# Storing the second normalisation in the first one's buffer, with the row copies, slot placement and query fold reordered in the pipelined pair loop

A Trainium2 kernel in raw Bass, reviewed for correctness before it was run.

## The reference

~~~python
import numpy as np
import jax
import jax.numpy as jnp
def _softmax(x, axis=-1):
    return jax.nn.softmax(x, axis=axis)
def _gelu(x):
    return jax.nn.gelu(x, approximate=True)
def _silu(x):
    return jax.nn.silu(x)
def _sigmoid(x):
    return jax.nn.sigmoid(x)
def _layernorm(x, axis=-1, eps=1e-05):
    m = jnp.mean(x, axis=axis, keepdims=True)
    v = jnp.var(x, axis=axis, keepdims=True)
    return (x - m) / jnp.sqrt(v + eps)
def _scatter_add(tgt, idx, src, axis=0):
    return tgt.at[idx].add(src)
def _segment_sum(src, seg, n):
    return jax.ops.segment_sum(src, seg, n)
kernel_name = 'mk_early_fusion_d1_tok_img256_r4_bab89b'
def setup_inputs(seed: int=0):
    np.random.seed(seed)
    _w = jnp.asarray
    def _rec_inputs():
        import jax
        import jax.numpy as jnp
        _rk = jax.random.key(seed)
        x = 7.57192e-06 + 1.00007 * jax.random.normal(jax.random.fold_in(_rk, 1), (16, 3, 224, 224), jnp.float32)
        txt = 0.00191194 + 0.0219993 * jax.random.normal(jax.random.fold_in(_rk, 2), (16, 512, 64), jnp.float32)
        return (x, txt)
    x, txt = _rec_inputs()
    def _L0_tok_setup():
        import jax, jax.numpy as jnp
        import numpy as np
        import math
        GRID = 28
        NUM_PATCHES = GRID * GRID
        PATCH = 8
        IN_CH = 3
        HIDDEN = 64
        BATCH = 64
        def build_grid_edges():
            edges = []
            for i in range(GRID):
                for j in range(GRID):
                    cur = i * GRID + j
                    if j < GRID - 1:
                        edges.append([cur, cur + 1])
                    if i < GRID - 1:
                        edges.append([cur, cur + GRID])
            e = np.asarray(edges, dtype=np.int32).T
            e = np.concatenate([e, e[::-1]], axis=1)
            return jnp.asarray(e)
        def sin_positional_encoding(n, d):
            pos = jnp.arange(n, dtype=jnp.float32)[:, None]
            div = jnp.exp(jnp.arange(0, d, 2, dtype=jnp.float32) * (-math.log(10000.0) / d))
            pe = jnp.zeros((n, d), dtype=jnp.float32)
            pe = pe.at[:, 0::2].set(jnp.sin(pos * div))
            pe = pe.at[:, 1::2].set(jnp.cos(pos * div))
            return pe
        key = jax.random.key(seed)
        ks = jax.random.split(key, 8)
        s = 0.02
        return {'x': jax.random.normal(ks[0], (BATCH, IN_CH, 224, 224), dtype=jnp.float32), 'W_embed': jax.random.normal(ks[1], (IN_CH * PATCH * PATCH, HIDDEN), dtype=jnp.float32) * s, 'b_embed': jax.random.normal(ks[2], (HIDDEN,), dtype=jnp.float32) * s, 'W_gcn': jax.random.normal(ks[3], (3, HIDDEN, HIDDEN), dtype=jnp.float32) * s, 'b_gcn': jax.random.normal(ks[4], (3, HIDDEN), dtype=jnp.float32) * s, 'W_out': jax.random.normal(ks[5], (HIDDEN, 64), dtype=jnp.float32) * s, 'b_out': jax.random.normal(ks[6], (64,), dtype=jnp.float32) * s, 'edge_index': build_grid_edges()}
    _L0_tok_all = _L0_tok_setup()
    _L0_tok_in = {k: v for k, v in _L0_tok_all.items() if k in ('W_embed', 'b_embed', 'W_gcn', 'b_gcn', 'W_out', 'b_out', 'edge_index')}
    del _L0_tok_all
    def _L0_attn_setup():
        import jax, jax.numpy as jnp
        import numpy as np
        import math
        PI = math.pi
        def _encode_phase(x, w1, b1, w2, b2):
            h = jnp.tanh(jnp.einsum('bld,ed->ble', x, w1) + b1)
            return jnp.tanh(jnp.einsum('bld,kd->blk', h, w2) + b2) * PI
        key = jax.random.key(seed)
        ks = jax.random.split(key, 12)
        B, L, D, K = (2, 512, 64, 32)
        s = 0.02
        return {'x': jax.random.normal(ks[0], (B, L, D), dtype=jnp.float32), 'kw1': jax.random.normal(ks[1], (D, D), dtype=jnp.float32) * s, 'kb1': jnp.zeros((D,), dtype=jnp.float32), 'kw2': jax.random.normal(ks[2], (K, D), dtype=jnp.float32) * s, 'kb2': jnp.zeros((K,), dtype=jnp.float32), 'qw1': jax.random.normal(ks[3], (D, D), dtype=jnp.float32) * s, 'qb1': jnp.zeros((D,), dtype=jnp.float32), 'qw2': jax.random.normal(ks[4], (K, D), dtype=jnp.float32) * s, 'qb2': jnp.zeros((K,), dtype=jnp.float32), 'vw': jax.random.normal(ks[5], (D, D), dtype=jnp.float32) * s, 'vb': jnp.zeros((D,), dtype=jnp.float32)}
    _L0_attn_all = _L0_attn_setup()
    _L0_attn_in = {k: v for k, v in _L0_attn_all.items() if k in ('kw1', 'kb1', 'kw2', 'kb2', 'qw1', 'qb1', 'qw2', 'qb2', 'vw', 'vb')}
    del _L0_attn_all
    def _L0_ffn_setup():
        import math
        import jax, jax.numpy as jnp
        import numpy as np
        CAPACITY_FACTOR = 1.25
        key = jax.random.key(seed)
        ks = jax.random.split(key, 5)
        B, L, D, F, E = (8, 2048, 64, 256, 8)
        h = jax.random.normal(ks[0], (B, L, D), dtype=jnp.float32)
        gate_w = jax.random.normal(ks[1], (D, E), dtype=jnp.float32) * 0.02
        gate_b = jnp.zeros((E,), dtype=jnp.float32)
        w1 = jax.random.normal(ks[2], (E, D, F), dtype=jnp.float32) * (1.0 / math.sqrt(D))
        b1 = jnp.zeros((E, F), dtype=jnp.float32)
        w2 = jax.random.normal(ks[3], (E, F, D), dtype=jnp.float32) * (1.0 / math.sqrt(F))
        b2 = jnp.zeros((E, D), dtype=jnp.float32)
        return {'h': h, 'gate_w': gate_w, 'gate_b': gate_b, 'w1': w1, 'b1': b1, 'w2': w2, 'b2': b2}
    _L0_ffn_all = _L0_ffn_setup()
    _L0_ffn_in = {k: v for k, v in _L0_ffn_all.items() if k in ('gate_w', 'gate_b', 'w1', 'b1', 'w2', 'b2')}
    del _L0_ffn_all
    return {'x': x, 'txt': txt, 'L0_tok_W_embed': _L0_tok_in['W_embed'], 'L0_tok_b_embed': _L0_tok_in['b_embed'], 'L0_tok_W_gcn': _L0_tok_in['W_gcn'], 'L0_tok_b_gcn': _L0_tok_in['b_gcn'], 'L0_tok_W_out': _L0_tok_in['W_out'], 'L0_tok_b_out': _L0_tok_in['b_out'], 'L0_tok_edge_index': _L0_tok_in['edge_index'], 'L0_attn_kw1': _L0_attn_in['kw1'], 'L0_attn_kb1': _L0_attn_in['kb1'], 'L0_attn_kw2': _L0_attn_in['kw2'], 'L0_attn_kb2': _L0_attn_in['kb2'], 'L0_attn_qw1': _L0_attn_in['qw1'], 'L0_attn_qb1': _L0_attn_in['qb1'], 'L0_attn_qw2': _L0_attn_in['qw2'], 'L0_attn_qb2': _L0_attn_in['qb2'], 'L0_attn_vw': _L0_attn_in['vw'], 'L0_attn_vb': _L0_attn_in['vb'], 'L0_ffn_gate_w': _L0_ffn_in['gate_w'], 'L0_ffn_gate_b': _L0_ffn_in['gate_b'], 'L0_ffn_w1': _L0_ffn_in['w1'], 'L0_ffn_b1': _L0_ffn_in['b1'], 'L0_ffn_w2': _L0_ffn_in['w2'], 'L0_ffn_b2': _L0_ffn_in['b2']}
def reference(x, txt, L0_tok_W_embed, L0_tok_b_embed, L0_tok_W_gcn, L0_tok_b_gcn, L0_tok_W_out, L0_tok_b_out, L0_tok_edge_index, L0_attn_kw1, L0_attn_kb1, L0_attn_kw2, L0_attn_kb2, L0_attn_qw1, L0_attn_qb1, L0_attn_qw2, L0_attn_qb2, L0_attn_vw, L0_attn_vb, L0_ffn_gate_w, L0_ffn_gate_b, L0_ffn_w1, L0_ffn_b1, L0_ffn_w2, L0_ffn_b2):
    import jax
    import jax.numpy as jnp
    def _L0_tok_ref(x, W_embed, b_embed, W_gcn, b_gcn, W_out, b_out, edge_index):
        import jax, jax.numpy as jnp
        import numpy as np
        import math
        GRID = 28
        NUM_PATCHES = GRID * GRID
        PATCH = 8
        IN_CH = 3
        HIDDEN = 64
        BATCH = 64
        def build_grid_edges():
            edges = []
            for i in range(GRID):
                for j in range(GRID):
                    cur = i * GRID + j
                    if j < GRID - 1:
                        edges.append([cur, cur + 1])
                    if i < GRID - 1:
                        edges.append([cur, cur + GRID])
            e = np.asarray(edges, dtype=np.int32).T
            e = np.concatenate([e, e[::-1]], axis=1)
            return jnp.asarray(e)
        def sin_positional_encoding(n, d):
            pos = jnp.arange(n, dtype=jnp.float32)[:, None]
            div = jnp.exp(jnp.arange(0, d, 2, dtype=jnp.float32) * (-math.log(10000.0) / d))
            pe = jnp.zeros((n, d), dtype=jnp.float32)
            pe = pe.at[:, 0::2].set(jnp.sin(pos * div))
            pe = pe.at[:, 1::2].set(jnp.cos(pos * div))
            return pe
        B = x.shape[0]
        N = NUM_PATCHES
        p = x.reshape(B, IN_CH, GRID, PATCH, GRID, PATCH)
        p = p.transpose(0, 2, 4, 1, 3, 5).reshape(B, N, IN_CH * PATCH * PATCH)
        h = p @ W_embed + b_embed + sin_positional_encoding(N, HIDDEN)[None]
        src, dst = (edge_index[0], edge_index[1])
        deg = jnp.zeros((N,), dtype=h.dtype).at[dst].add(1.0) + 1.0
        dinv = deg ** (-0.5)
        enorm = (dinv[src] * dinv[dst])[None, :, None]
        snorm = (1.0 / deg)[None, :, None]
        for i in range(3):
            hw = h @ W_gcn[i]
            agg = hw * snorm
            agg = agg.at[:, dst].add(hw[:, src] * enorm)
            h = jax.nn.relu(agg + b_gcn[i])
        return h @ W_out + b_out
    def _L0_attn_ref(x, kw1, kb1, kw2, kb2, qw1, qb1, qw2, qb2, vw, vb):
        import jax, jax.numpy as jnp
        import numpy as np
        import math
        PI = math.pi
        def _encode_phase(x, w1, b1, w2, b2):
            h = jnp.tanh(jnp.einsum('bld,ed->ble', x, w1) + b1)
            return jnp.tanh(jnp.einsum('bld,kd->blk', h, w2) + b2) * PI
        B, L, D = x.shape
        key_phase = _encode_phase(x, kw1, kb1, kw2, kb2)
        query_phase = _encode_phase(x, qw1, qb1, qw2, qb2)
        K = key_phase.shape[-1]
        value = jnp.einsum('bld,ed->ble', x, vw) + vb
        cos_k = jnp.cos(key_phase)[..., None]
        sin_k = jnp.sin(key_phase)[..., None]
        v_exp = value[:, :, None, :]
        mem_real = jnp.cumsum(cos_k * v_exp, axis=1)
        mem_imag = jnp.cumsum(sin_k * v_exp, axis=1)
        cos_q = jnp.cos(query_phase)[..., None]
        sin_q = jnp.sin(query_phase)[..., None]
        retrieved = jnp.sum(mem_real * cos_q + mem_imag * sin_q, axis=2)
        positions = jnp.arange(1, L + 1, dtype=x.dtype)
        norm = jnp.sqrt(positions * K)[None, :, None]
        return retrieved / norm
    def _L0_ffn_ref(h, gate_w, gate_b, w1, b1, w2, b2):
        import math
        import jax, jax.numpy as jnp
        import numpy as np
        CAPACITY_FACTOR = 1.25
        B, L, D = h.shape
        E = gate_w.shape[1]
        T = B * L
        C = max(1, math.ceil(CAPACITY_FACTOR * T / E))
        x = h.reshape(T, D)
        logits = x @ gate_w + gate_b
        probs = jax.nn.softmax(logits, axis=-1)
        idx = jnp.argmax(probs, axis=-1)
        prb = jnp.take_along_axis(probs, idx[:, None], axis=1)[:, 0]
        one_hot = jax.nn.one_hot(idx, E, dtype=jnp.float32)
        pos = (jnp.cumsum(one_hot, axis=0) * one_hot).sum(-1).astype(jnp.int32) - 1
        kept = pos < C
        pos_safe = jnp.where(kept, pos, C)
        buf = jnp.zeros((E, C, D), dtype=h.dtype).at[idx, pos_safe].set(x, mode='drop')
        hmid = jax.nn.relu(jnp.einsum('ecd,edf->ecf', buf, w1) + b1[:, None, :])
        ybuf = jnp.einsum('ecf,efd->ecd', hmid, w2) + b2[:, None, :]
        pos_g = jnp.minimum(pos, C - 1)
        y_tok = ybuf[idx, pos_g] * (prb * kept)[:, None]
        y = y_tok.reshape(B, L, D)
        y = jnp.nan_to_num(y, nan=0.0, posinf=10000.0, neginf=-10000.0)
        return y
    h = _L0_tok_ref(x, L0_tok_W_embed, L0_tok_b_embed, L0_tok_W_gcn, L0_tok_b_gcn, L0_tok_W_out, L0_tok_b_out, L0_tok_edge_index)
    h = jnp.concatenate([h, txt], axis=1)
    h = h + _L0_attn_ref(_layernorm(h, axis=-1), L0_attn_kw1, L0_attn_kb1, L0_attn_kw2, L0_attn_kb2, L0_attn_qw1, L0_attn_qb1, L0_attn_qw2, L0_attn_qb2, L0_attn_vw, L0_attn_vb)
    h = h + _L0_ffn_ref(_layernorm(h, axis=-1), L0_ffn_gate_w, L0_ffn_gate_b, L0_ffn_w1, L0_ffn_b1, L0_ffn_w2, L0_ffn_b2)
    return h
_drawn_inputs = setup_inputs
def setup_inputs(seed=0):
    import zlib
    import numpy as np
    out = dict(_drawn_inputs(seed))
    spreads = {'L0_attn_kb1': (0.0, 0.8),
     'L0_attn_kb2': (0.0, 0.1),
     'L0_attn_qb1': (0.0, 0.8),
     'L0_attn_qb2': (0.0, 0.1),
     'L0_attn_vb': (0.0, 0.1),
     'L0_ffn_gate_b': (0.0, 0.8),
     'L0_ffn_b1': (0.0, 0.8),
     'L0_ffn_b2': (0.0, 2.0)}
    factors = {'x': 8.0,
     'txt': 5.263,
     'L0_tok_W_embed': 8.0,
     'L0_tok_b_embed': 8.0,
     'L0_tok_W_gcn': 4.24,
     'L0_attn_kw1': 8.0,
     'L0_attn_kw2': 8.0,
     'L0_attn_qw1': 8.0,
     'L0_attn_qw2': 8.0,
     'L0_ffn_gate_w': 8.0,
     'L0_ffn_w1': 8.0,
     'L0_ffn_w2': 8.0}
    for name, (base, spread) in spreads.items():
        noise = np.random.default_rng([zlib.crc32(name.encode()), seed]).standard_normal(out[name].shape)
        drawn = base * np.exp(spread * noise) if base else spread * noise
        out[name] = jnp.asarray(drawn.astype(out[name].dtype))
    for name, factor in factors.items():
        out[name] = (out[name] * factor).astype(out[name].dtype)
    return out
~~~

## The kernel before

This version passed the check below.

Parts that the change does not touch are left out, as marked.

~~~python
import concourse.bass as bass
from concourse import mybir
from contextlib import ExitStack
F32 = mybir.dt.float32
F16 = mybir.dt.float16
I32 = mybir.dt.int32
ALU = mybir.AluOpType
ACT = mybir.ActivationFunctionType
AX = mybir.AxisListType
P = 128
BATCH = 16
PAIRS = BATCH // 2
D = 64
GRID = 28
PATCH = 8
CHANNELS = 3
SIDE = GRID * PATCH
NODES = GRID * GRID
TEXT = 512
L = NODES + TEXT
EDGES = 2 * 2 * GRID * (GRID - 1)
LAYERS = 3
PHASES = 32
EXPERTS = 8
HIDDEN = 256
TOKENS = BATCH * L
CAPACITY = -(-5 * TOKENS // (4 * EXPERTS))
LN_EPS = 1e-5
RSQRT_SEED = float(0x5F3759DF)
PI = 3.141592653589793
NODE_CHUNK, NODE_CHUNKS = 112, NODES // 112
TEXT_CHUNK, TEXT_CHUNKS = 128, TEXT // 128
CHUNKS = NODE_CHUNKS + TEXT_CHUNKS
ROWS = 2 * CHUNKS
GROUPS = [(0, 4, 112, 0), (4, 7, 112, 448), (7, 11, 128, 784)]
SCORE_FILLS = [(0, 1), (2, 3), (4, 5), (6,), (7, 8), (9, 10)]
EDGE_P = 126
EDGE_CHUNKS = EDGES // EDGE_P
EDGE_UNROLL = 4
ROW = 132
ROW_H, ROW_PRB, ROW_TOK = D, 2 * D, 2 * D + 1
NOWHERE = 1 << 20
TILE = 120
TILES = CAPACITY // TILE
STEP_TILES = 3
STEPS = TILES // STEP_TILES
STEP_COLS = STEP_TILES * TILE
EXPERT_PAIRS = EXPERTS // 2
SLOTS = 3
TURNS = STEPS // SLOTS
TOK_USES = ["embed", "hw0", "agg0", "hw1", "agg1", "hw2", "agg2", "out"]
ATT_USES = ["xnT", "q1", "k1", "v", "q2", "k2", "xn2T", "kT", "kv", "out"]
WEIGHT_LOADS = 12 + 2 * (LAYERS + 4 + 4 + 1 + 6 + 4 + 3)
ZEROED = 6
BASE = {0: 8 * PAIRS, 1: 8 * PAIRS, 2: 10 * PAIRS, 3: 10 * PAIRS, 4: 10 * PAIRS, 5: 3 * PAIRS, 7: 2 * PAIRS}
LOOP_STEPS = 125
FFN_LOOP_STEPS = 21
_widths = [("ident", P), ("causal", P), ("position", NODES), ("nodes", NODES), ("rnorm", CHUNKS),
           ("expert_less_8", EXPERTS), ("slot_base", EXPERTS), ("carry", EXPERTS * ROWS), ("token", ROWS),
           ("fold", 1), ("sin_scale", 1), ("sin_bias", 1), ("block_start", NODE_CHUNKS)]
CONST = {}
_at = 0
# ... lines 63 to 65 left out
CONST_COLS = _at
# ... lines 67 to 70 left out
def later(step, k):
    ep, i, u = step
    i, u = i + (u + k) // SLOTS, (u + k) % SLOTS
    if isinstance(i, int) and i >= TURNS:
        ep, i = ep + 1, i - TURNS
    return (ep, i, u) if ep < EXPERT_PAIRS else None
# ... lines 77 to 92 left out
def build(nc, d):
    ctx = ExitStack()
    with ctx:
        def sb(name, shape, dt=F32):
            return ctx.enter_context(nc.sbuf_tensor("sb_" + name, shape, dt))
        def sem(name):
            return ctx.enter_context(nc.semaphore(name))
        slots = nc.dram_tensor("expert_slots", [EXPERTS * CAPACITY, ROW], F32, kind="Internal").ap()
# ... lines 101 to 116 left out
        gate_b = sb("gate_b", [P, 2, EXPERTS])
        b2_row = sb("b2_row", [P, EXPERTS, D])
        w1 = sb("w1", [P, EXPERT_PAIRS, 2, HIDDEN])
        w2 = sb("w2", [P, EXPERTS, 2, P])
        adj = sb("adj", [NODE_CHUNK, NODE_CHUNKS, NODES])
        pos_b = sb("pos_b", [P, NODES])
        image = sb("image", [96, GRID, SIDE])
        hT = sb("hT", [P, NODES])
        hw = sb("hw", [NODE_CHUNK, NODE_CHUNKS, P])
        h0 = sb("h0", [P, CHUNKS, 2, D])
        xn = sb("xn", [P, CHUNKS, 2, D])
        xnT = sb("xnT", [P, L])
        h1q, h1k = sb("h1q", [P, L]), sb("h1k", [P, L])
        tq, tk = sb("tq", [P, L]), sb("tk", [P, L])
        phq, phk = sb("phq", [P, L]), sb("phk", [P, L])
        phq_pad = sb("phq_pad", [P, 2, L])
        phk_tok = sb("phk_tok", [P, CHUNKS, P])
        xn2 = phk_tok
        v_pad = sb("v_pad", [P, CHUNKS, 4, D])
        state = sb("state", [P, CHUNKS, P])
        h1 = sb("h1", [P, ROWS, D])
        masked = sb("masked", [P, 3, 4, P])
        rows = sb("rows", [P, ROWS, ROW])
        small = sb("small", [P, 24, ROWS])
        stats = sb("stats", [P, ROWS, 6])
        route = sb("route", [P, 8, ROWS * EXPERTS])
        onehot16 = sb("onehot16", [P, ROWS * EXPERTS], F16)
        base = sb("base", [P, EXPERTS])
        slot_idx = sb("slot_idx", [P, ROWS], I32)
        far_edges = sb("far_edges", [1, 1], I32)
        near_sum = sb("near_sum", [NODE_CHUNK, NODE_CHUNKS])
        far_sum = sb("far_sum", [NODE_CHUNK, NODE_CHUNKS + 1])
        junk = [sb(f"junk{i}", [P, 1]) for i in range(2)]
        nodes16 = hT[:, 0:NODES // 2].bitcast(F16)
        ident16 = sb("ident16", [P, P], F16)
# ... lines 152 to 155 left out
        hot_dst = v_pad[:, :, :, :].rearrange("p a b c -> p (a b c)")[:, 0:EDGE_UNROLL * NODES // 4].bitcast(F16)\
            .rearrange("p (u n) -> p u n", u=EDGE_UNROLL)
        self_loop = [rows[0:NODE_CHUNK, :, :].rearrange("p a b -> p (a b)")[:, 1372 * k:1372 * k + 1372].bitcast(F16)
                     .rearrange("p (s n) -> p s n", s=NODE_CHUNKS) for k in range(2)]
        diag = phk_tok[0:NODE_CHUNK, 0:NODE_CHUNKS, 0:NODE_CHUNK]
        blank = image[:, :, :].rearrange("p a b -> p (a b)")[0:60, 0:27 * ROW].rearrange("p (n r) -> p n r", r=ROW)
        def flat(t, p, n):
# ... lines 163 to 167 left out
        expert_rows = [flat(state, TILE, CHUNKS * P)[:, 408 * u:408 * u + 408]
                       .rearrange("p (v n r) -> p v n r", v=2, r=ROW - D) for u in range(SLOTS)]
        xT = [t[:, 0:STEP_COLS] for t in (xnT, h1q, h1k)]
        mid = [flat(t, P, 4 * STEP_COLS).rearrange("p (v h n) -> p v h n", v=2, h=2) for t in (phq_pad, v_pad, masked)]
        y_work = [flat(t, TILE, 2 * STEP_TILES * D).rearrange("p (v n d) -> p v n d", v=2, d=D)
                  for t in (tq, tk, phq, phk)]
        y_out = [flat(h0, TILE, CHUNKS * P)[:, 384 * u:384 * u + 384].rearrange("p (v n d) -> p v n d", v=2, d=D)
                 for u in range(SLOTS)]
        y_token = [sb(f"y_token{u}", [TILE, 2 * STEP_TILES], I32) for u in range(SLOTS)]
        TB, HB, YB = 7, [0, 1, 2, 3], [4, 5]
        bank = [ctx.enter_context(nc.psum_tensor(f"bank{i}", [P, 512], F32)) for i in range(8)]
        A, X, S, R = [0, 1], [2, 3, 4], [5, 6], 7
# ... lines 180 to 190 left out
        dve_steps = sem("dve_steps")
        hot_ready = sem("hot_ready")
        hot_used = sem("hot_used")
        self_ready = sem("self_ready")
        counts_drained = sem("counts_drained")
        degree_filled = sem("degree_filled")
        diag_ready = sem("diag_ready")
        dinv_filled = sem("dinv_filled")
        far_ready, far_filled, far_known = sem("far_ready"), sem("far_filled"), sem("far_known")
        adj_ready = sem("adj_ready")
        xn_ready = sem("xn_ready")
        folded = sem("folded")
        phq_ready = sem("phq_ready")
        phk_ready = sem("phk_ready")
        phq_padded = sem("phq_padded")
        xn2_ready = sem("xn2_ready")
        h0_kept = sem("h0_kept")
        h1_in_rows = sem("h1_in_rows")
        shifted_ready = sem("shifted_ready")
        exp_ready = sem("exp_ready")
        onehot_ready = sem("onehot_ready")
        slots_ready = sem("slots_ready")
        rows_scattered = sem("rows_scattered")
        h1_written = sem("h1_written")
        rows_free = sem("rows_free")
        expert_xn_loaded = [sem(f"expert_xn_loaded{u}") for u in range(SLOTS)]
        rows_loaded = [sem(f"rows_loaded{u}") for u in range(SLOTS)]
        y_ready = sem("y_ready")
        y_scattered = [sem(f"y_scattered{u}") for u in range(SLOTS)]
        pool_steps = sem("pool_steps")
        pool_waits, dve_waits = sem("pool_waits"), sem("dve_waits")
        block = ctx.enter_context(nc.Block())
        def att_fill(q, use):
            if use == "xn2T":
                if isinstance(q, int) and q == PAIRS - 1:
                    return PAIRS * len(ATT_USES) - 1
                return (q + 1) * len(ATT_USES) + ATT_USES.index(use) - 1
            at = ATT_USES.index(use)
            if at > ATT_USES.index("xn2T") or not (isinstance(q, int) and q == 0):
                at -= 1
            return q * len(ATT_USES) + at
        def att_filled(eng, q, use, g):
            eng.wait_ge(filled[X[g]], att_fill(q, use) + 1)
        def att_free(eng, q, use, g):
# ... lines 235 to 255 left out
        HALVES = [(0, 4, 0, 448), (4, 7, 448, 336)]
        @block.sync
        def _(sp):
# ... lines 259 to 303 left out
            def load_image(p):
                for s in range(2):
                    for b in range(2):
                        for c in range(CHANNELS):
                            row = 48 * s + 24 * b + 8 * c
                            src = d["x"][bass.ds(p * 2 + b, 1), c].rearrange("o (g i) w -> i (o g) w", i=PATCH)
                            sp.dma_start(image[row:row + PATCH, :, 0:SIDE - s], src[:, :, s:SIDE])\
                                .then_inc(image_loaded, 16)
            def load_text(p):
                for b in range(2):
                    src = d["txt"][bass.ds(p * 2 + b, 1)].rearrange("o (t p) d -> p (o t) d", p=TEXT_CHUNK)
                    sp.dma_start(h0[:, NODE_CHUNKS:, b, :], src).then_inc(text_loaded, 16)
            def store_h1(q):
                for b in range(2):
                    dst = d["out"][bass.ds(q * 2 + b, 1)]
                    src = rows[:, :, ROW_H:ROW_H + D].rearrange("p (c b) d -> p c b d", b=2)[:, :, b, :]
                    sp.dma_start(dst[:, 0:NODES].rearrange("o (c p) d -> p (o c) d", p=NODE_CHUNK),
                                 src[0:NODE_CHUNK, 0:NODE_CHUNKS]).then_inc(h1_written, 16)
                    sp.dma_start(dst[:, NODES:L].rearrange("o (c p) d -> p (o c) d", p=TEXT_CHUNK),
                                 src[:, NODE_CHUNKS:]).then_inc(h1_written, 16)
            load_image(0)
            sp.wait_ge(zeroed, 2)
# ... lines 326 to 328 left out
            def turn(p, r):
                if not (isinstance(p, int) and p == PAIRS - 1):
                    sp.wait_ge(filled[A[1]], p * len(TOK_USES) + 1)
                    load_image(p + 1)
                sp.wait_ge(h0_kept, p)
                load_text(p)
                if r is not None:
                    sp.wait_ge(slots_ready, r + 1)
                    sp.wait_ge(h1_in_rows, r + 1)
                    store_h1(r)
            turn(1, None)
# ... lines 340 to 342 left out
            for r in (PAIRS - 2, PAIRS - 1):
                sp.wait_ge(slots_ready, r + 1)
                sp.wait_ge(h1_in_rows, r + 1)
                store_h1(r)
            sp.wait_ge(rows_scattered, PAIRS * ROWS * 16)
            def expert_tiles(step, v):
                ep, i, u = step
                e = 2 * ep + v
                src = slots[e * CAPACITY:(e + 1) * CAPACITY, :].rearrange("(p n) r -> p n r", p=TILE)
                return src[:, bass.ds((i * SLOTS + u) * STEP_TILES, STEP_TILES), :]
            def load_xn(step):
                for v in range(2):
# ... lines 355 to 382 left out
        def _(pool):
# ... lines 384 to 392 left out
            pool.memset(state[:, :, :].rearrange("p a b -> p (a b)"), 0.0).then_inc(zeroed, 1)
            pool.wait_ge(hot_used, 2 * EDGE_CHUNKS)
            pool.memset(phq_pad[:, :, :].rearrange("p a b -> p (a b)"), 0.0).then_inc(zeroed, 1)
            pool.memset(v_pad[:, :, :, :].rearrange("p a b c -> p (a b c)"), 0.0).then_inc(zeroed, 1)
            pool.memset(rows[:, :, :].rearrange("p a b -> p (a b)"), 0.0).then_inc(zeroed, 1)
            def pad_queries(q):
                for g, (c0, c1, n, t0) in enumerate(GROUPS):
                    w = (c1 - c0) * n
                    wait_apart(pool, phq_ready, 3 * q + g + 1, pool_waits)
                    for b in range(2):
                        half = slice(b * D, b * D + D)
                        ins = pool.tensor_scalar(phq_pad[half, b, t0:t0 + w], phq[half, t0:t0 + w], 1.0, 0.0,
                                                 ALU.mult, ALU.add)
                        ins.then_inc(phq_padded, 1)
                wait_apart(pool, phq_padded, 6 * q + 6, pool_waits)
            def scatter_rows(q):
                pool.wait_ge(slots_ready, q + 1)
                wait_apart(pool, h1_in_rows, q + 1, pool_waits)
                for r in range(ROWS):
                    n = tokens_in(r // 2)
                    pool.indirect_dma_start(
                        slots, bass.IndirectOffsetOnAxis(ap=slot_idx[0:n, r:r + 1], axis=0), rows[0:n, r, :], None,
                        bounds_check=EXPERTS * CAPACITY - 1, oob_is_err=False).then_inc(rows_scattered, 16)
            pool.wait_ge(zeroed, ZEROED)
            pool.wait_ge(blank_written, 2 * 16 * EXPERTS)
            pool.sem_inc(rows_free, 1)
            def route_rows(r):
                scatter_rows(r)
                pool.wait_ge(rows_scattered, (r + 1) * ROWS * 16)
                pool.wait_ge(h1_written, (r + 1) * 4 * 16)
                pool.sem_inc(rows_free, 1)
            pad_queries(0)
            with pool.Fori(1, PAIRS) as q:
                pad_queries(q)
                route_rows(q - 1)
            route_rows(PAIRS - 1)
            pool.wait_ge(h1_written, PAIRS * 4 * 16)
            with pool.Fori(0, EXPERT_PAIRS * TURNS) as m:
                for u in range(SLOTS):
                    wait_apart(pool, y_ready, m * SLOTS + u + 1, pool_waits)
                    for v in range(2):
                        for n in range(STEP_TILES):
# ... lines 435 to 442 left out
        def _(act):
            def copy_tok_hw(p, l):
                for h, (s0, s1, _, _) in enumerate(HALVES):
                    tok_filled(act, p, f"hw{l}", h)
                    act.activation(hw[:, s0:s1, :],
                                   bank[A[h]][0:NODE_CHUNK, 0:(s1 - s0) * P].rearrange("p (s n) -> p s n", n=P),
                                   ACT.Copy).then_inc(drained[A[h]], 1)
            def att_columns(q, use, dst, func, col):
                for g, (c0, c1, n, t0) in enumerate(GROUPS):
                    w = (c1 - c0) * n
                    att_filled(act, q, use, g)
                    b = {} if col is None else {"bias": bias[:, col:col + 1]}
                    act.activation(dst[:, t0:t0 + w], bank[X[g]][:, 0:w], func, **b).then_inc(drained[X[g]], 1)
            def sines(q, src, dst, first, ready):
                for g, (c0, c1, n, t0) in enumerate(GROUPS):
                    w = (c1 - c0) * n
                    act.wait_ge(folded, 6 * q + first + g + 1)
                    act.activation(dst[:, t0:t0 + w], src[:, t0:t0 + w], ACT.Sin, bias=cst("sin_bias"),
                                   scale=cst("sin_scale")).then_inc(ready, 1)
            def step(p, q, r):
                if q is not None:
                    act.activation(junk[0][:, :], cst("sin_bias"), ACT.Silu)
                    att_columns(q, "xnT", xnT, ACT.Copy, None)
                    att_columns(q, "q1", h1q, ACT.Tanh, 4)
                    att_columns(q, "k1", h1k, ACT.Tanh, 5)
                if p is not None:
                    copy_tok_hw(p, 0)
                if q is not None:
                    att_columns(q, "q2", tq, ACT.Tanh, 6)
                    att_columns(q, "k2", tk, ACT.Tanh, 7)
                if r is not None:
                    act.wait_ge(rows_free, r + 1)
                    act.wait_ge(xn2_ready, 3 * r + 3)
                    act.activation(rows[:, :, 0:D], xn2[:, :, :].rearrange("p c (b d) -> p (c b) d", d=D), ACT.Copy)
                    att_columns(r, "xn2T", xnT, ACT.Copy, None)
                if p is not None:
                    copy_tok_hw(p, 1)
                if q is not None:
                    sines(q, tk, phk, 3, phk_ready)
                    sines(q, tq, phq, 0, phq_ready)
                if r is not None:
                    act.wait_ge(shifted_ready, r + 1)
                    act.activation(route[:, 1, :], route[:, 0, :], ACT.Exp).then_inc(exp_ready, 1)
                if q is not None:
                    for g, (c0, c1, n, _) in enumerate(GROUPS):
                        att_filled(act, q, "kT", g)
                        act.activation(phk_tok[0:n, c0:c1, :],
                                       bank[X[g]][0:n, 0:(c1 - c0) * P].rearrange("p (c n) -> p c n", n=P),
                                       ACT.Copy).then_inc(drained[X[g]], 1)
                if r is not None:
                    act.activation(rows[:, :, ROW_H:ROW_H + D], h1[:, :, :], ACT.Copy).then_inc(h1_in_rows, 1)
                if p is not None:
                    copy_tok_hw(p, 2)
                if q is not None:
                    if r is not None:
                        act.wait_ge(h1_in_rows, r + 1)
                    act.activation(h1[:, :, :], h0[:, :, :, :].rearrange("p c b d -> p (c b) d"), ACT.Copy)\
                        .then_inc(h0_kept, 1)
            act.wait_ge(consts_loaded, 16)
            act.wait_ge(weights_loaded, WEIGHT_LOADS * 16)
            step(0, None, None)
            step(1, 0, None)
            with act.Fori(2, PAIRS) as it:
                step(it, it - 1, it - 2)
            step(None, PAIRS - 1, PAIRS - 2)
            step(None, None, PAIRS - 1)
            def copy_columns(step):
                act.wait_ge(filled[TB], BASE[TB] + number(step) + 1)
                act.activation(xT[step[2]], bank[TB][:, 0:STEP_COLS], ACT.Copy).then_inc(drained[TB], 1)
            def relu_hidden(step):
                for v, h in ((0, 0), (0, 1), (1, 0)):
                    b = HB[2 * v + h]
                    act.wait_ge(filled[b], BASE[b] + number(step) + 1)
                    act.activation(mid[step[2]][:, v, h, :], bank[b][:, 0:STEP_COLS], ACT.Relu,
                                   bias=b1_col[:, 2 * step[0] + v, h:h + 1]).then_inc(drained[b], 1)
            def expert_step(step):
                if later(step, 2):
                    copy_columns(later(step, 2))
                if later(step, 1):
                    relu_hidden(later(step, 1))
            act.wait_ge(expert_w_loaded, EXPERTS * 4 * 16)
            copy_columns((0, 0, 0))
            copy_columns((0, 0, 1))
            relu_hidden((0, 0, 0))
            for ep in range(EXPERT_PAIRS):
                with act.Fori(0, TURNS - 1) as i:
                    for u in range(SLOTS):
                        expert_step((ep, i, u))
# ... lines 531 to 533 left out
        def _(pe):
# ... lines 535 to 585 left out
            def aggregate(p, l, h, banded):
# ... lines 587 to 601 left out
                ins.then_inc(filled[A[h]], 1)
            def turn_tokens(q, use, src, ready):
                for g, (c0, c1, n, _) in enumerate(GROUPS):
                    pe.wait_ge(ready, 3 * q + g + 1)
                    att_free(pe, q, use, g)
                    for c in range(c0, c1):
                        ins = pe.transpose(bank[X[g]][:, (c - c0) * n:(c - c0 + 1) * n], src(c, n),
                                           cst("ident")[0:n, 0:n])
                    ins.then_inc(filled[X[g]], 1)
            def project(q, use, w, src):
                for g, (c0, c1, n, t0) in enumerate(GROUPS):
                    cols = (c1 - c0) * n
                    att_free(pe, q, use, g)
                    ins = pe.matmul(bank[X[g]][:, 0:cols], w[:, :], src[:, t0:t0 + cols], start=True, stop=True)
                    ins.then_inc(filled[X[g]], 1)
            def values(q):
                for g, (c0, c1, n, _) in enumerate(GROUPS):
                    att_free(pe, q, "v", g)
                    for c in range(c0, c1):
                        t = first_token(c)
                        ins = pe.matmul(bank[X[g]][0:n, (c - c0) * P:(c - c0 + 1) * P], xnT[:, t:t + n], v_w[:, :],
                                        start=True, stop=True)
                    ins.then_inc(filled[X[g]], 1)
# ... lines 625 to 633 left out
            def key_values(q):
                for g, (c0, c1, n, _) in enumerate(GROUPS):
                    att_free(pe, q, "kv", g)
                    for c in range(c0, c1):
                        ins = pe.matmul(bank[X[g]][:, (c - c0) * P:(c - c0 + 1) * P], phk_tok[0:n, c, :],
                                        v_pad[0:n, c, 0:4:3, :], start=True, stop=True)
                    ins.then_inc(filled[X[g]], 1)
# ... lines 641 to 649 left out
            def retrieve(q, f):
                score_drained(pe, q, f)
                for j, c in enumerate(SCORE_FILLS[f]):
# ... lines 653 to 660 left out
                    for b in range(2):
                        ins = pe.matmul(o, masked[0:n, f % 3, 2 * j + b, 0:n], v_pad[0:n, c, 2 * b:2 * b + 2, :],
                                        start=(c == 0 and b == 0), stop=(b == 1))
                    if c == c1 - 1:
                        ins.then_inc(filled[X[g]], 1)
            def gates(q):
                route_free(pe, q, 0)
                for c in range(CHUNKS):
                    if c in (0, 4, 7):
                        att_drained(pe, q, "xn2T", (0, 4, 7).index(c))
                    t, n = first_token(c), tokens_in(c)
                    ins = pe.matmul(bank[R][0:n, 16 * c:16 * c + 16], xnT[:, t:t + n], gate_w[:, :],
                                    start=True, stop=True)
                ins.then_inc(filled[R], 1)
# ... lines 675 to 683 left out
            def step(p, q, r, banded):
                if p is not None:
                    embed(p)
                if q is not None:
                    turn_tokens(q, "xnT", lambda c, n: xn[0:n, c, :, :].rearrange("p b d -> p (b d)"),
                                xn_ready)
                    project(q, "q1", q1_w, xnT)
                    project(q, "k1", k1_w, xnT)
                if p is not None:
                    node_products(p, "hw0", gcn_w[:, 0, :])
                if q is not None:
                    values(q)
                    project(q, "q2", q2_w, h1q)
                    project(q, "k2", k2_w, h1k)
                if p is not None:
                    aggregate(p, 0, 0, banded)
                    aggregate(p, 0, 1, banded)
                if r is not None:
                    turn_tokens(r, "xn2T", lambda c, n: xn2[0:n, c, :], xn2_ready)
                if p is not None:
                    node_products(p, "hw1", gcn_w[:, 1, :])
# ... lines 705 to 798 left out
        def _(dve):
# ... lines 800 to 872 left out
            for s in range(NODE_CHUNKS):
                for h, (_, _, n0, w) in enumerate(HALVES):
                    ins = dve.scalar_tensor_tensor(adj[:, s, n0:n0 + w], adj[:, s, n0:n0 + w], dinv[:, s:s + 1],
                                                   bank[h][0:NODE_CHUNK, 0:w], ALU.mult, ALU.mult)
            ins.then_inc(adj_ready, 1)
            dve.wait_ge(far_filled, 1)
            dve.tensor_copy(far_edges[:, :], bank[2][0:1, 0:1]).then_inc(far_known, 1)
            dve.wait_ge(weights_loaded, WEIGHT_LOADS * 16)
            done(dve.tensor_scalar(pos_b[:, :], cst("position"), bias[:, 0:1], None, ALU.add))
            dve.wait_ge(zeroed, ZEROED)
            dve.wait_ge(adj_ready, 1)
            settle()
            for b in range(8):
                dve.sem_inc(drained[b], 1)
            def row_stats(src, r0, r1):
                for r in range(r0, r1):
                    done(dve.bn_stats(stats[:, r, :], src[:, r, :]))
            def layer_norm(src, dst, ready):
                settle()
                me, mo, se, so = (stats[:, :, k] for k in (1, 4, 2, 5))
                mean, dm, var, t, y, vh = (small[:, k, :] for k in range(6))
                done(dve.tensor_tensor(mean, me, mo, ALU.add))
                done(dve.tensor_tensor(dm, me, mo, ALU.subtract))
                done(dve.tensor_tensor(var, se, so, ALU.add))
                settle()
                done(dve.tensor_scalar(mean, mean, 0.5, None, ALU.mult))
                done(dve.tensor_tensor(dm, dm, dm, ALU.mult))
                done(dve.tensor_scalar(var, var, 1.0 / D, LN_EPS, ALU.mult, ALU.add))
                settle()
                wide = mean.unsqueeze(2).to_broadcast([P, ROWS, D])
                done(dve.tensor_tensor(dst, src, wide, ALU.subtract))
                done(dve.scalar_tensor_tensor(var, dm, 0.25, var, ALU.mult, ALU.add))
                settle()
                rsqrt(y, var, vh, t)
                for c0, c1, _, _ in GROUPS:
                    part = slice(2 * c0, 2 * c1)
                    dve.tensor_tensor(dst[:, part, :], dst[:, part, :],
                                      y[:, part].unsqueeze(2).to_broadcast([P, 2 * (c1 - c0), D]), ALU.mult)\
                        .then_inc(ready, 1)
            h0_rows = h0[:, :, :, :].rearrange("p c b d -> p (c b) d")
            xn2_rows = xn2[:, :, :].rearrange("p c (b d) -> p (c b) d", d=D)
            xn_rows = xn[:, :, :, :].rearrange("p c b d -> p (c b) d")
            def store_embedding(p):
                for h, (_, _, n0, w) in enumerate(HALVES):
                    tok_filled(dve, p, "embed", h)
                    dve.tensor_tensor(hT[:, n0:n0 + w], bank[A[h]][:, 0:w], pos_b[:, n0:n0 + w], ALU.add)\
                        .then_inc(drained[A[h]], 1)
            def relu_nodes(p, l):
                for h, (_, _, n0, w) in enumerate(HALVES):
                    tok_filled(dve, p, f"agg{l}", h)
                    dve.tensor_scalar(hT[:, n0:n0 + w], bank[A[h]][:, 0:w], bias[:, l + 1:l + 2], 0.0,
                                      ALU.add, ALU.max).then_inc(drained[A[h]], 1)
            def store_nodes(p):
                if not (isinstance(p, int) and p == 0):
                    dve.wait_ge(h0_kept, p)
                for h, (s0, s1, _, _) in enumerate(HALVES):
                    tok_filled(dve, p, "out", h)
                    dve.tensor_tensor(h0[0:NODE_CHUNK, s0:s1, :, :],
# ... lines 931 to 941 left out
            def store_values(q):
                for g, (c0, c1, n, _) in enumerate(GROUPS):
                    att_filled(dve, q, "v", g)
                    dve.tensor_tensor(v_pad[0:n, c0:c1, 0:4:3, :],
                                      bank[X[g]][0:n, 0:(c1 - c0) * P].rearrange("p (c b d) -> p c b d", b=2, d=D),
                                      v_b[0:n].unsqueeze(1).to_broadcast([n, c1 - c0, 2, D]),
                                      ALU.add).then_inc(drained[X[g]], 1)
            def fold(q, use, t):
                for g, (c0, c1, n, t0) in enumerate(GROUPS):
                    w = (c1 - c0) * n
                    att_drained(dve, q, use, g)
                    dve.scalar_tensor_tensor(t[:, t0:t0 + w], t[:, t0:t0 + w], cst("fold"), t[:, t0:t0 + w],
                                             ALU.mult, ALU.max).then_inc(folded, 1)
            def add_states(q):
                for g, (c0, c1, _, _) in enumerate(GROUPS):
                    att_filled(dve, q, "kv", g)
                    for c in range(c0, c1):
                        at = (c - c0) * P
# ... lines 960 to 968 left out
                    dve.tensor_copy(junk[1][:, :], bank[X[g]][:, 0:1]).then_inc(drained[X[g]], 1)
            def mask_scores(q, f):
                score_filled(dve, q, f)
                n, k = tokens_in(SCORE_FILLS[f][0]), 2 * len(SCORE_FILLS[f])
                dve.tensor_tensor(masked[0:n, f % 3, 0:k, 0:n], score_view(f, n)[:, 0:k, :],
                                  cst("causal", n)[:, 0:n].unsqueeze(1).to_broadcast([n, k, n]), ALU.mult)\
                    .then_inc(drained[S[f % 2]], 1)
            def add_retrieved(q, g):
                c0, c1, n, _ = GROUPS[g]
                att_filled(dve, q, "out", g)
                dve.wait_ge(h0_kept, q + 1)
                for c in range(c0, c1):
                    ins = dve.scalar_tensor_tensor(
                        h1[0:n, 2 * c:2 * c + 2, :],
                        bank[X[g]][0:n, (c - c0) * P:(c - c0 + 1) * P].rearrange("p (b d) -> p b d", b=2),
                        cst("rnorm", n)[:, c:c + 1], h1[0:n, 2 * c:2 * c + 2, :], ALU.mult, ALU.add)
                ins.then_inc(drained[X[g]], 1)
            def norm_h1(r):
                for g in range(3):
                    att_drained(dve, r, "out", g)
                row_stats(h1, 0, ROWS)
                layer_norm(h1[:, :, :], xn2_rows, xn2_ready)
            def by_expert(k):
                return route[:, k, :].rearrange("p (r e) -> p r e", e=EXPERTS)
            def wide(x):
                return x.unsqueeze(2).to_broadcast([P, ROWS, EXPERTS])
            def wide_e(x):
                return x.unsqueeze(1).to_broadcast([P, ROWS, EXPERTS])
            def shift_logits(q):
                route_filled(dve, q, 0)
                for n, c0, c1 in ((NODE_CHUNK, 0, NODE_CHUNKS), (TEXT_CHUNK, NODE_CHUNKS, CHUNKS)):
                    ins = dve.tensor_tensor(route[0:n, 2, 16 * c0:16 * c1].rearrange("p (c k) -> p c k", k=16),
                                            bank[R][0:n, 16 * c0:16 * c1].rearrange("p (c k) -> p c k", k=16),
                                            gate_b[0:n].rearrange("p b e -> p (b e)").unsqueeze(1)
                                            .to_broadcast([n, c1 - c0, 16]), ALU.add)
                    if c0:
                        ins.then_inc(drained[R], 1)
                    else:
                        done(ins)
# ... lines 1008 to 1012 left out
            def choose(q):
# ... lines 1014 to 1023 left out
                done(dve.tensor_tensor(by_expert(3), by_expert(2), wide(prb), ALU.is_ge))
                dve.wait_ge(rows_free, q + 1)
                done(dve.tensor_copy(rows[:, :, ROW_PRB], prb))
                settle()
                done(dve.tensor_tensor(by_expert(3), by_expert(3), wide_e(cst("expert_less_8")), ALU.mult))
# ... lines 1029 to 1033 left out
                dve.tensor_copy(onehot16[:, :], route[:, 4, :]).then_inc(onehot_ready, 1)
            def place(q):
                route_filled(dve, q, 1)
                n = ROWS * EXPERTS
# ... lines 1038 to 1058 left out
                done(dve.tensor_scalar(route[:, 6, :], route[:, 7, :], float(CAPACITY), float(NOWHERE), ALU.is_gt, ALU.mult))
                done(dve.tensor_tensor(by_expert(7), by_expert(7), wide_e(cst("slot_base")), ALU.add))
                settle()
                done(dve.tensor_tensor(route[:, 7, :], route[:, 7, :], route[:, 6, :], ALU.add))
                settle()
                done(dve.tensor_tensor(route[:, 7, :], route[:, 7, :], route[:, 4, :], ALU.mult))
                settle()
                done(dve.tensor_reduce(small[:, 11, :], by_expert(7), AX.X, ALU.add))
                done(dve.tensor_copy(rows[:, :, ROW_TOK].bitcast(I32), cst("token")))
                settle()
                done(dve.tensor_scalar(cst("token"), cst("token"), float(2 * L), None, ALU.add))
                dve.tensor_copy(slot_idx[:, :], small[:, 11, :]).then_inc(slots_ready, 1)
                settle()
            def step(p, q, r):
                if p is not None:
                    store_embedding(p)
                if r is not None:
                    norm_h1(r)
                if q is not None:
                    store_values(q)
                    fold(q, "q2", tq)
                    fold(q, "k2", tk)
                if p is not None:
                    relu_nodes(p, 0)
                if r is not None:
                    shift_logits(r)
                if p is not None:
                    relu_nodes(p, 1)
                if r is not None:
                    choose(r)
                if q is not None:
                    add_states(q)
                if q is not None:
                    mask_scores(q, 0)
                    mask_scores(q, 1)
                if p is not None:
                    relu_nodes(p, 2)
                if r is not None:
                    place(r)
                if q is not None:
                    mask_scores(q, 2)
                if p is not None:
                    store_nodes(p)
                    text_stats(p)
                if q is not None:
                    mask_scores(q, 3)
                    add_retrieved(q, 0)
                    mask_scores(q, 4)
                    mask_scores(q, 5)
                if p is not None:
                    node_stats(p)
                if q is not None:
                    add_retrieved(q, 1)
                    add_retrieved(q, 2)
                if p is not None:
                    layer_norm(h0_rows, xn_rows, xn_ready)
            step(0, None, None)
            step(1, 0, None)
            total = steps.n
            with dve.Fori(2, PAIRS) as it:
                steps.begin((it - 2) * LOOP_STEPS + total)
                step(it, it - 1, it - 2)
                assert steps.n == LOOP_STEPS, steps.n
            steps.begin(total + (PAIRS - 2) * LOOP_STEPS)
            step(None, PAIRS - 1, PAIRS - 2)
            step(None, None, PAIRS - 1)
            total = steps.base + steps.n
            def relu_hidden(step):
                b = HB[3]
                dve.wait_ge(filled[b], BASE[b] + number(step) + 1)
                dve.tensor_scalar(mid[step[2]][:, 1, 1, :], bank[b][:, 0:STEP_COLS],
                                  b1_col[:, 2 * step[0] + 1, 1:2], 0.0, ALU.add, ALU.max).then_inc(drained[b], 1)
            def expert_step(step):
                if later(step, 1):
# ... lines 1133 to 1158 left out
                settle()
                if not (isinstance(m, int) and m == 0):
                    dve.wait_ge(y_scattered[u], m * 2 * STEP_TILES * 16)
                done(dve.tensor_copy(y_token[u][:, :], er[:, :, ROW_TOK - D].bitcast(I32)))
# ... lines 1163 to 1183 left out
def constants():
# ... lines 1185 to 1202 left out
    put("token", np.repeat(first, 2)[None] + np.tile([0, L], CHUNKS)[None] + p[:, None])
    cosine = (p % D < PHASES)
    put("fold", np.where(cosine, -1, 1)[:, None])
    put("sin_scale", np.where(cosine, -PI, PI)[:, None])
    put("sin_bias", np.where(cosine, PI / 2, 0)[:, None])
    put("block_start", p[:, None] + np.arange(NODE_CHUNKS)[None] * NODE_CHUNK)
    return c
def kernel(**inputs):
# ... lines 1211 to 1225 left out
    d = {n: nc.dram_tensor("in_" + n, a.shape, mybir.dt.from_np(a.dtype), kind="ExternalInput").ap()
         for n, a in arrays.items()}
    d["out"] = nc.dram_tensor("out_rows", (BATCH, L, D), F32, kind="ExternalOutput").ap()
# ... lines 1229 to 1232 left out
~~~

## The change

The normalised attention output no longer borrows `phk_tok`. It now shares `xn` with the token-stage normalisation, so ScalarE can copy it into `rows` late in the step instead of stalling on `rows_free` early. A new semaphore, `norm_in_rows`, tells GpSimd and VectorE when that copy is done. VectorE fills the gap before the reciprocal square root with the query fold, and it places tokens into expert slots after the next pair's normalisation has been handed to TensorE.

~~~diff
--- before.py
+++ after.py
@@ -130,9 +130,9 @@
         tq, tk = sb("tq", [P, L]), sb("tk", [P, L])
         phq, phk = sb("phq", [P, L]), sb("phk", [P, L])
         phq_pad = sb("phq_pad", [P, 2, L])
         phk_tok = sb("phk_tok", [P, CHUNKS, P])
-        xn2 = phk_tok
+        xn2 = xn[:, :, :, :].rearrange("p c b d -> p c (b d)")
         v_pad = sb("v_pad", [P, CHUNKS, 4, D])
         state = sb("state", [P, CHUNKS, P])
         h1 = sb("h1", [P, ROWS, D])
         masked = sb("masked", [P, 3, 4, P])
@@ -204,9 +204,9 @@
         phk_ready = sem("phk_ready")
         phq_padded = sem("phq_padded")
         xn2_ready = sem("xn2_ready")
         h0_kept = sem("h0_kept")
-        h1_in_rows = sem("h1_in_rows")
+        h1_in_rows, norm_in_rows = sem("h1_in_rows"), sem("norm_in_rows")
         shifted_ready = sem("shifted_ready")
         exp_ready = sem("exp_ready")
         onehot_ready = sem("onehot_ready")
         slots_ready = sem("slots_ready")
@@ -406,9 +406,10 @@
                         ins.then_inc(phq_padded, 1)
                 wait_apart(pool, phq_padded, 6 * q + 6, pool_waits)
             def scatter_rows(q):
                 pool.wait_ge(slots_ready, q + 1)
-                wait_apart(pool, h1_in_rows, q + 1, pool_waits)
+                pool.wait_ge(h1_in_rows, q + 1)
+                wait_apart(pool, norm_in_rows, q + 1, pool_waits)
                 for r in range(ROWS):
                     n = tokens_in(r // 2)
                     pool.indirect_dma_start(
                         slots, bass.IndirectOffsetOnAxis(ap=slot_idx[0:n, r:r + 1], axis=0), rows[0:n, r, :], None,
@@ -470,11 +471,8 @@
                 if q is not None:
                     att_columns(q, "q2", tq, ACT.Tanh, 6)
                     att_columns(q, "k2", tk, ACT.Tanh, 7)
                 if r is not None:
-                    act.wait_ge(rows_free, r + 1)
-                    act.wait_ge(xn2_ready, 3 * r + 3)
-                    act.activation(rows[:, :, 0:D], xn2[:, :, :].rearrange("p c (b d) -> p (c b) d", d=D), ACT.Copy)
                     att_columns(r, "xn2T", xnT, ACT.Copy, None)
                 if p is not None:
                     copy_tok_hw(p, 1)
                 if q is not None:
@@ -488,17 +486,22 @@
                         att_filled(act, q, "kT", g)
                         act.activation(phk_tok[0:n, c0:c1, :],
                                        bank[X[g]][0:n, 0:(c1 - c0) * P].rearrange("p (c n) -> p c n", n=P),
                                        ACT.Copy).then_inc(drained[X[g]], 1)
+                if p is not None:
+                    copy_tok_hw(p, 2)
                 if r is not None:
+                    act.wait_ge(rows_free, r + 1)
                     act.activation(rows[:, :, ROW_H:ROW_H + D], h1[:, :, :], ACT.Copy).then_inc(h1_in_rows, 1)
-                if p is not None:
-                    copy_tok_hw(p, 2)
                 if q is not None:
                     if r is not None:
                         act.wait_ge(h1_in_rows, r + 1)
                     act.activation(h1[:, :, :], h0[:, :, :, :].rearrange("p c b d -> p (c b) d"), ACT.Copy)\
                         .then_inc(h0_kept, 1)
+                if r is not None:
+                    act.wait_ge(xn2_ready, 3 * r + 3)
+                    act.activation(rows[:, :, 0:D], xn[:, :, :, :].rearrange("p c b d -> p (c b) d"), ACT.Copy)\
+                        .then_inc(norm_in_rows, 1)
             act.wait_ge(consts_loaded, 16)
             act.wait_ge(weights_loaded, WEIGHT_LOADS * 16)
             step(0, None, None)
             step(1, 0, None)
@@ -886,9 +889,9 @@
                 dve.sem_inc(drained[b], 1)
             def row_stats(src, r0, r1):
                 for r in range(r0, r1):
                     done(dve.bn_stats(stats[:, r, :], src[:, r, :]))
-            def layer_norm(src, dst, ready):
+            def layer_norm(src, dst, ready, between=None):
                 settle()
                 me, mo, se, so = (stats[:, :, k] for k in (1, 4, 2, 5))
                 mean, dm, var, t, y, vh = (small[:, k, :] for k in range(6))
                 done(dve.tensor_tensor(mean, me, mo, ALU.add))
@@ -902,16 +905,17 @@
                 wide = mean.unsqueeze(2).to_broadcast([P, ROWS, D])
                 done(dve.tensor_tensor(dst, src, wide, ALU.subtract))
                 done(dve.scalar_tensor_tensor(var, dm, 0.25, var, ALU.mult, ALU.add))
                 settle()
+                if between:
+                    between()
                 rsqrt(y, var, vh, t)
                 for c0, c1, _, _ in GROUPS:
                     part = slice(2 * c0, 2 * c1)
                     dve.tensor_tensor(dst[:, part, :], dst[:, part, :],
                                       y[:, part].unsqueeze(2).to_broadcast([P, 2 * (c1 - c0), D]), ALU.mult)\
                         .then_inc(ready, 1)
             h0_rows = h0[:, :, :, :].rearrange("p c b d -> p (c b) d")
-            xn2_rows = xn2[:, :, :].rearrange("p c (b d) -> p (c b) d", d=D)
             xn_rows = xn[:, :, :, :].rearrange("p c b d -> p (c b) d")
             def store_embedding(p):
                 for h, (_, _, n0, w) in enumerate(HALVES):
                     tok_filled(dve, p, "embed", h)
@@ -982,13 +986,12 @@
                         h1[0:n, 2 * c:2 * c + 2, :],
                         bank[X[g]][0:n, (c - c0) * P:(c - c0 + 1) * P].rearrange("p (b d) -> p b d", b=2),
                         cst("rnorm", n)[:, c:c + 1], h1[0:n, 2 * c:2 * c + 2, :], ALU.mult, ALU.add)
                 ins.then_inc(drained[X[g]], 1)
-            def norm_h1(r):
+            def h1_stats(r):
                 for g in range(3):
                     att_drained(dve, r, "out", g)
                 row_stats(h1, 0, ROWS)
-                layer_norm(h1[:, :, :], xn2_rows, xn2_ready)
             def by_expert(k):
                 return route[:, k, :].rearrange("p (r e) -> p r e", e=EXPERTS)
             def wide(x):
                 return x.unsqueeze(2).to_broadcast([P, ROWS, EXPERTS])
@@ -1072,12 +1075,18 @@
             def step(p, q, r):
                 if p is not None:
                     store_embedding(p)
                 if r is not None:
-                    norm_h1(r)
+                    h1_stats(r)
                 if q is not None:
                     store_values(q)
+                if r is not None:
+                    if q is not None:
+                        att_filled(dve, q, "xnT", 2)
+                    layer_norm(h1[:, :, :], xn_rows, xn2_ready, q is not None and (lambda: fold(q, "q2", tq)))
+                elif q is not None:
                     fold(q, "q2", tq)
+                if q is not None:
                     fold(q, "k2", tk)
                 if p is not None:
                     relu_nodes(p, 0)
                 if r is not None:
@@ -1092,10 +1101,8 @@
                     mask_scores(q, 0)
                     mask_scores(q, 1)
                 if p is not None:
                     relu_nodes(p, 2)
-                if r is not None:
-                    place(r)
                 if q is not None:
                     mask_scores(q, 2)
                 if p is not None:
                     store_nodes(p)
@@ -1110,9 +1117,13 @@
                 if q is not None:
                     add_retrieved(q, 1)
                     add_retrieved(q, 2)
                 if p is not None:
+                    if r is not None:
+                        dve.wait_ge(norm_in_rows, r + 1)
                     layer_norm(h0_rows, xn_rows, xn_ready)
+                if r is not None:
+                    place(r)
             step(0, None, None)
             step(1, 0, None)
             total = steps.n
             with dve.Fori(2, PAIRS) as it:
~~~

## The check

The check is the build for the chip, then a run in the instruction-level simulator with its race detector on. The run must end, and the outputs must be finite and agree with the reference within bounds. The ways it can end:

A. it passes
B. a data race: two accesses to the same memory (SBUF, PSUM or DRAM) that nothing orders, a PSUM bank conflict among them
C. a semaphore race: a wait that different increments can meet, or an increment or clear that is not ordered with a wait and can change what the wait sees
D. deadlock or hang: instructions wait on each other for ever, whether the build finds the cycle, the simulator stops, or the run times out
E. NaN or inf turns up in an output or on the way
F. wrong values: finite, but they differ from the reference by more than the check allows
G. a read of memory that was never written or still holds another tile's data, or an access out of bounds
H. the build refuses the kernel: no space, an operand or instruction that the hardware rules do not allow, or a check of the builder such as low-precision accumulation
I. the chip stops the program with an error

## The review, before the run

**`xn`, now shared.** Two VectorE layer norms write it: one for pair r early in the step (`xn2_ready`), one for pair p at the end (`xn_ready`). TensorE reads it for `xnT(q)` and `xn2T(r)`. ScalarE reads it in the last copy of its step, `rows[:, :, 0:D]`, which increments `norm_in_rows`.

- Write r after the `xnT(q)` read: `att_filled(dve, q, "xnT", 2)` waits for 10q on `filled[X[2]]`. `store_values(q)` has already waited for a later fill of that bank. Safe.
- Write p after the `xn2T(r)` read and ScalarE's copy: `dve.wait_ge(norm_in_rows, r + 1)`. ScalarE drained `xn2T(r)` before that copy, so TensorE's read is covered too. Safe for every loop trip, it = 2..7.
- Epilogue: `step(None, 6+1, 6)` has p = None. The `norm_in_rows` wait sits under `if p is not None`, so it is not emitted. `step(None, None, 7)` has q = None, so the `xnT` wait is absent too. VectorE then runs `layer_norm(h1[:, :, :], xn_rows, xn2_ready, ...)` for r = 7, and its subtract overwrites all of `xn`.

**Can anything else order ScalarE's r = 6 read of `xn` before that subtract?**
- `h0_kept` = 8, awaited in `add_retrieved(7, g)`, is incremented by the instruction just before the copy, so it does not cover it.
- `h1_in_rows` is earlier still.
- `att_drained(dve, 7, "out", g)` counts bank drains that all precede the copy or belong to VectorE.
- `route_filled(dve, 6, 1)` comes from TensorE, and none of the TensorE code shown waits, before that fill, on ScalarE after that copy.
- The copy's only signal is `norm_in_rows` = 7. GpSimd waits on it in `scatter_rows(6)` and then raises `rows_free` to 8. VectorE reads that in `choose(7)`, which comes after `layer_norm`.
- ScalarE's next instruction waits for `xn2T(7)`, which itself needs the new `xn`.

No path closes this. In time the copy probably finishes first, because VectorE still has masks, `place(6)` and 22 `bn_stats` to run. The values would likely be right, but the write-after-read has no semaphore. The old alias had no such gap: ScalarE's read of `phk_tok` preceded its own `kT` writes, which TensorE and then VectorE followed.

**`h1`.** ScalarE overwrites `h1` with `h0` before its moved `xn2_ready` wait. VectorE's reads of the old `h1` are still covered: ScalarE has passed `xn2T(r)` (TensorE waited on `xn2_ready`) and `shifted_ready` r+1. Safe.

**`rows`.** Both ScalarE writes follow `rows_free` r+1. The scatter waits for `slots_ready`, `h1_in_rows` and `norm_in_rows`. `store_h1` reads columns 64..127 while the norm copy writes 0..63, so they are disjoint. Safe.

**`phk_tok`.** ScalarE's `kT` writes wait for a TensorE fill issued after TensorE's earlier reads. Safe.

**Deadlock.** In the loop, ScalarE's norm copy needs `rows_free` r+1, `xn2_ready` and `hw2`, all earlier in VectorE's order. `fold(q, "q2")` inside the norm needs only ScalarE's q2 drain, which precedes `xn2T`. `place(r)` at the end delays `store_h1(r)` and `rows_free`, but nothing needed before that point in the step depends on them. The image for p+1 is already requested. No cycle.

**Counts.** The `done` calls per loop step are unchanged, so `LOOP_STEPS` 125 should hold. `fold` uses `folded`, in the same q2-then-k2 order. `wait_apart` calls on GpSimd are unchanged in number. `norm_in_rows` has one producer, with eight increments.

**Scratch, shapes, numerics.** The layer norm between `choose` and `place` uses `small` 0..5, and the visible part of `place` uses only `small[:, 11]`. The view `p c (b d)` of `xn` matches the old layout. The arithmetic is unchanged.

**Least trusted place:** the guard `if p is not None` around the `norm_in_rows` wait, at the passage from `step(None, PAIRS - 1, PAIRS - 2)` to `step(None, None, PAIRS - 1)`.

Chances: A 0.14, B 0.76, C 0.02, D 0.03, E 0.01, F 0.02, G 0.01, H 0.01, I 0.00

Forecast: B

## The result

The version failed with a data race.

~~~text
RaceCondition: Single-core race (core 0)
WRITE(sb_xn) without proper synchronization with prior op READ(sb_xn) which is Activation instruction #298, but this WRITE is only synchronized with Activation instructions through #297.
Prior Instruction I-1399 : ACT Activation wait:S[xn2_ready]>=21 out=[dt.float32@sb_rows_set:[[2904, 128], [132, 22], [1, 64]]] in=[dt.float32@sb_xn_set:[[1408, 128], [1, 1408]], 0, 1, 0] func=ActivationFunctionType.Copy  update:S[norm_in_rows]++1
Current Instruction I-5891 : DVE TensorTensor wait:S[dve_steps]>=1007 out=[dt.float32@sb_xn_set:[[1408, 128], [1, 1408]]] in=[dt.float32@sb_h1_set:[[1408, 128], [1, 1408]], dt.float32@sb_small_set:[[528, 128], [1, 22], [0, 64]]] op=AluOpType.subtract  update:S[dve_steps]++1
~~~

## The repair

A later version passed the same check. Against the failing version:

~~~diff
--- before.py
+++ after.py
@@ -1076,18 +1076,20 @@
                 if p is not None:
                     store_embedding(p)
                 if r is not None:
                     h1_stats(r)
                 if q is not None:
                     store_values(q)
                 if r is not None:
                     if q is not None:
                         att_filled(dve, q, "xnT", 2)
+                    else:
+                        dve.wait_ge(norm_in_rows, r)
                     layer_norm(h1[:, :, :], xn_rows, xn2_ready, q is not None and (lambda: fold(q, "q2", tq)))
                 elif q is not None:
                     fold(q, "q2", tq)
                 if q is not None:
                     fold(q, "k2", tk)
                 if p is not None:
                     relu_nodes(p, 0)
                 if r is not None:
                     shift_logits(r)
~~~

## Why

**What shares the buffer.** The change makes `xn` serve two normalisations. ScalarE now reads it in the last instruction of its step: `act.activation(rows[:, :, 0:D], xn[:, :, :, :].rearrange("p c b d -> p (c b) d"), ACT.Copy)`. The only semaphore that this copy raises is `norm_in_rows`. VectorE waits on it in one place, `dve.wait_ge(norm_in_rows, r + 1)`, which is nested under `if p is not None`.

**Where the guard suffices.** In the loop all three indices are present. Near its end, trip `it` waits for `norm_in_rows` to reach `it - 1`, before the token-stage norm writes `xn`. The last trip, `it` = 7, waits for 6, so the copies for r = 0 to 5 are finished. This also orders those copies before the r = 6 write of `xn` in `step(None, PAIRS - 1, PAIRS - 2)`.

**Where it fails.** In that drain step `p` is None, so VectorE has no wait for the seventh copy, r = 6, before its next write of `xn`. The next step is `step(None, None, PAIRS - 1)`. There `q` is None too, so `att_filled(dve, q, "xnT", 2)` is skipped. VectorE runs `h1_stats(7)` and then `layer_norm`, whose subtract overwrites the whole of `xn`.

**The tool's message.** The read waits for `S[xn2_ready]>=21`. The code's threshold is `3 * r + 3`, so r = 6. The write is a DVE subtract from `sb_h1` into `sb_xn`. The only later norm from `h1` is that of r = 7. The write is ordered behind ScalarE only through #297, and the copy is #298. The activation just before the copy in the code is the `h0` to `h1` copy that increments `h0_kept`, and `add_retrieved(7, g)` waits for `h0_kept` to reach 8. That fits #297, although the tool does not name that instruction.

**No indirect route.** `norm_in_rows` = 7 does reach GpSimd in `scatter_rows(6)`, which leads to `rows_free` = 8. VectorE waits for that only in `choose(7)`, after the norm. ScalarE's next step begins by waiting for `xn2T(7)`, which depends on the write in question. The wait on `dve_steps` orders VectorE only against itself.

**The repair.** The two added lines are `else:` and `dve.wait_ge(norm_in_rows, r)`. The branch is taken only when `r` is set and `q` is None, which is the final step alone. There `r` is 7, and seven increments mean that the copies for r = 0 to 6 are finished. This is a cure: the wait is attached to completion of the very read that was unprotected. It adds no cycle: the waits before the r = 6 copy, for `rows_free` at 7 and `xn2_ready` at 21, are met without the r = 7 norm, and the repaired version ran to its end. Nothing else in the repair changes anything.

The reordered `place`, the fold passed as `between`, the new GpSimd wait and the moved row copies all stay in the passing version. The repair needs none of them undone, but the move of the `xn` copy to the end of ScalarE's step belongs to the cause: no ScalarE increment that VectorE waits for before the r = 7 norm comes after that copy.

**Not settled.** The failing run ended at the race report, so it does not show whether its values would have been right.

## On a chip

The Trainium skill's overview page says that engines run independently and that unsynchronised access to the same memory is a real hazard, so the missing order exists on a chip as well. If VectorE got ahead, pair 6's `rows[:, :, 0:D]` could carry pair 7's mean-subtracted values into the experts. Code order makes this unlikely, because the ScalarE copy directly follows the one that raises `h0_kept`, while VectorE still has masks, `place(6)` and 22 `bn_stats` to do; no chip run is shown.

## The review in hindsight

The review forecast B and named the exact pair of accesses: ScalarE's r = 6 copy out of `xn` and VectorE's r = 7 subtract. The deciding step was to treat the epilogue as its own case: "`step(None, 6+1, 6)` has p = None. The `norm_in_rows` wait sits under `if p is not None`, so it is not emitted."

It then tested other signals that might have closed the gap. The remark that `h0_kept` "is incremented by the instruction just before the copy, so it does not cover it" matches the tool's "only synchronized with Activation instructions through #297". It also followed `norm_in_rows` through GpSimd to `rows_free` and saw that VectorE meets it only in `choose(7)`, after the write. No real flaw shows in the argument.

## What to carry to other kernels

When a buffer is given a second use in a software-pipelined loop, list every step call, prologue and drain included, and check for each one that the wait guarding the reuse is actually emitted. A wait nested under one stage's `is not None` test disappears in the steps where that stage is absent, even if another stage still overwrites the buffer there. When a nearby semaphore seems to cover a read, check whether its increment comes before or after that read in the reader's own order. A signal one instruction too early does not order the read.
